# A change to a kernel

A Trainium2 kernel in raw Bass. Each change is traced through the code before it is run; then its result is given, and at the end why.

## The inputs

The reference program's inputs, by name, type and shape:

~~~text
x: float32 [32, 32, 512]
cond_128: float32 [32, 128]
fside_S_0: float32 [32]
L0_cond_weight: float32 [32, 8, 9]
L0_cond_c_weight: float32 [32, 128]
L0_ffn_w_gate: float32 [8, 170, 64]
L0_ffn_w_up: float32 [8, 170, 64]
L0_ffn_w_down: float32 [8, 64, 170]
L1_cond_W0: float32 [128, 128]
L1_cond_b0: float32 [128]
L1_cond_W1: float32 [128, 128]
L1_cond_b1: float32 [128]
L1_cond_W2: float32 [128, 8]
L1_cond_b2: float32 [8]
L1_cond_weight: float32 [8, 32, 32, 1]
L1_cond_bias_k: float32 [8, 32]
L1_ffn_gate_w: float32 [32, 512]
L1_ffn_expert_w: float32 [32, 512, 512]
L1_ffn_expert_b: float32 [32, 512]
~~~

## The kernel

This version passes the check below. Parts that the changes do not touch are left out, as marked.

~~~python
import concourse.bass as bass
from concourse import mybir
from contextlib import ExitStack
F32 = mybir.dt.float32
F32R = mybir.dt.float32r
BF16 = mybir.dt.bfloat16
I32 = mybir.dt.int32
U32 = mybir.dt.uint32
ALU = mybir.AluOpType
ACT = mybir.ActivationFunctionType
AX = mybir.AxisListType
P = 128
NB, CH, D = 32, 32, 512
TOK = NB * CH
NT = TOK // P
NPT = P // CH
R = D // P
TAPS = 9
QW = P + 2
OCT = 8
IN8, HID8, OUT8 = D // OCT, 170, D // OCT
OB = P // OCT
HC = -(-HID8 // OB)
HALF = TOK // 2
TPH = NT // 2
BW = HC * IN8
KC = 8
E = 32
DC = D // P
U = 8
EARLY = 3
LAG = 3
XU = 2
G0 = E // U
CHUNKS = TOK // P
XMAX = 16
PADROW = 1 << 20
C_ID, C_IO, C_MK, C_TRI, C_THR, C_ONE = 0, 128, 160, 164, 196, 204
CF_W = C_ONE + P
B_UP, B_ONE = 0, P
CB_W = 2 * P
def build_adaln_ffn(nc, a):
    ctx = ExitStack()
    with ctx:
        def dram(name, shape, dt):
            return nc.dram_tensor(name, shape, dt, kind="Internal").ap()
        y_tab = dram("y_tab", (TOK, D), F32)
        slots = dram("slots", ((CHUNKS + 1) * P * E, 4), I32)
        picked = dram("picked", (2 * TOK, D), F32)
        slots_v = slots.rearrange("(c p e) w -> c p e w", p=P, e=E)
        cur = [-(-nc.sbuf_base // 32) * 32]
        def region(size):
            at = cur[0]
            cur[0] += -(-size // 32) * 32
            assert cur[0] <= nc.sbuf_usable_end, (cur[0], nc.sbuf_usable_end)
            return at
        def put(name, shape, dt, at):
            return nc.alloc_sbuf_tensor_at(name, shape, dt, offset=at)
        def own(name, shape, dt):
            n = 4 if dt != BF16 else 2
            for s in shape[1:]:
                n *= s
            return put(name, shape, dt, region(n))
        class Cursor:
            def __init__(self, at, size):
                self.at, self.end = at, at + size
            def put(self, name, shape, dt):
                n = 4 if dt != BF16 else 2
                for s in shape[1:]:
                    n *= s
                t = put(name, shape, dt, self.at)
                self.at += -(-n // 32) * 32
                assert self.at <= self.end, name
                return t
        MB = R * HC * P * 4
        YB = R * TOK * 4
        r_m = region(2 * MB)
        mg = put("mg", [P, R, HC, P], F32R, r_m)
        mu = put("mu", [P, R, HC, P], F32R, r_m + MB)
        r_y = region(2 * YB)
        y0hi = put("y0hi", [P, R, TOK], F32R, r_y)
        y0lo = put("y0lo", [P, R, TOK], F32R, r_y + YB)
        md = own("md", [P, HC, D], F32R)
        r_h = region(2 * HC * HALF * 4)
        hhi = put("hhi", [P, HC, HALF], F32R, r_h)
        hlo = put("hlo", [P, HC, HALF], F32R, r_h + HC * HALF * 4)
        acc = own("acc", [P, NT, D], F32)
        r_w = region(EARLY * DC * D * 4)
        r_t = region(4 * D * 4)
        stmp = put("stmp", [P, 2, D], F32, r_t)
        htmp = put("htmp", [P, 2, D], F32, r_t + 2 * D * 4)
# ... lines 92 to 110 left out
        tern = put("tern", [P, 3, BW], BF16, r_t)
        low = put("low", [P, BW], F32, r_t + 3 * BW * 2)
        convt = put("convt", [P, 2, R, P], F32, r_yr)
        ex = Cursor(r_m, 2 * MB)
        wring = [put(f"wring{i}", [P, DC, D], F32, r_w + i * DC * D * 4) for i in range(EARLY)]
        wring += [ex.put(f"wring{i}", [P, DC, D], F32) for i in range(EARLY, U)]
        eh = Cursor(r_h, 2 * HC * HALF * 4)
        yg = [eh.put(f"yg{i}", [P, D], F32) for i in range(U)]
        xT = [eh.put(f"xT{i}", [P, DC, P], F32) for i in range(2)]
        res = [eh.put(f"res{i}", [P, D], F32) for i in range(U)]
        fin = put("fin", [P, 2, NT, D], F32, r_y)
        cf = own("cf", [P, CF_W], F32)
        cbf = own("cbf", [P, CB_W], BF16)
        eb = own("eb", [E, D], F32)
        bd = own("bd", [P, NT, P], F32)
        gwt = own("gwt", [P, DC, E], F32)
        rec = own("rec", [P, NT, 2, 4], I32)
        rect = [own(f"rect{i}", [P, 4], I32) for i in range(U)]
        amat = own("amat", [P, NT, E], BF16)
        b01 = own("b01", [P, 2], F32)
        rows = own("rows", [1, CH + KC], F32)
# ... lines 132 to 146 left out
        junk = own("junk", [P, E], F32)
# ... lines 148 to 153 left out
        before = own("before", [E, XMAX], F32)
        lst = own("lst", [1, 2 * XMAX + 1 + XMAX], F32)
        todo = own("todo", [1, 2 * XMAX + 1], I32)
        bank = [ctx.enter_context(nc.psum_tensor(f"bank{i}", [P, 512], F32)) for i in range(8)]
        CONV = bank[0:2]
        CBB = bank[2:4]
        PG, PU = bank[2:4], bank[5:7]
        PD = (bank[4], bank[7])
        G, UU, DN = bank[0:2], bank[2:4], bank[5:7]
        BY, BT = bank[4], bank[7]
        XT, RS = bank[0:2], bank[2:4]
        def sem(name):
            return ctx.enter_context(nc.semaphore(name))
        consts_in, conds_in, base_in, rest_in = (sem(s) for s in ("consts_in", "conds_in", "base_in", "rest_in"))
        xp_in = [sem(f"xp_in{g}") for g in range(NT)]
        acc_in = sem("acc_in")
        pads_in = sem("pads_in")
        w_in = [sem(f"w_in{u}") for u in range(U)]
        dve_chain, act_chain = sem("dve_chain"), sem("act_chain")
        ctx_mm, diag_done, cb_mm, cb_done = (sem(s) for s in ("ctx_mm", "diag_done", "cb_mm", "cb_done"))
        h1_mm, h1_done, h2_mm, h2_done = (sem(s) for s in ("h1_mm", "h1_done", "h2_mm", "h2_done"))
# ... lines 175 to 178 left out
        conv_mm, convt_done, y0hi_done, y0lo_done = (sem(s) for s in ("conv_mm", "convt_done", "y0hi_done", "y0lo_done"))
        g_mm, u_mm, silu_done, h_done, hhi_done, hlo_done = (sem(s) for s in ("g_mm", "u_mm", "silu_done", "h_done", "hhi_done", "hlo_done"))
# ... lines 181 to 183 left out
        gap_done, th_done, choice_done, pos_mm, slots_done, combt_done, eb_mm, acc2_done = (
            sem(s) for s in ("gap_done", "th_done", "choice_done", "pos_mm", "slots_done", "combt_done", "eb_mm", "acc2_done"))
        recs_out = sem("recs_out")
        cnt_mm, more_done, incl_mm, before_done, list_mm, todo_done = (
            sem(s) for s in ("cnt_mm", "more_done", "incl_mm", "before_done", "list_mm", "todo_done"))
        rec_in = [sem(f"rec_in{u}") for u in range(U)]
        yg_in = [sem(f"yg_in{u}") for u in range(U)]
        res_out = [sem(f"res_out{u}") for u in range(U)]
        yg_zero, pool_steps = sem("yg_zero"), sem("pool_steps")
        xt_mm, xt_done, r_mm, res_done = (sem(s) for s in ("xt_mm", "xt_done", "r_mm", "res_done"))
        fin_in = [sem(f"fin_in{j}") for j in range(NT)]
        out_done, out_stored = sem("out_done"), sem("out_stored")
        ident = cf[:, C_ID:C_ID + P]
        iota = cf[:, C_IO:C_IO + E]
        bmask = cf[:, C_MK:C_MK + NPT]
        ones = cf[:, C_ONE:C_ONE + P]
        NCONST, NCOND, NREST = 5, 11, 5
        block = ctx.enter_context(nc.Block())
        def down_parts(g):
            return () if g < 2 else (g - 2,) if g < NT - 1 else range(NT - 3, OCT)
        @block.sync
        def _(sp):
            sp.dma_start(cond[:], a["condT"]).then_inc(conds_in, 16)
            sp.dma_start(cwt[:], a["cwT"]).then_inc(conds_in, 16)
            sp.dma_start(rows[:], a["rows"]).then_inc(conds_in, 16)
            sp.dma_start(cf[:], a["cf"]).then_inc(consts_in, 16)
            sp.dma_start(xp[:, 0:NPT], a["xp"][:, 0:NPT]).then_inc(xp_in[0], 16)
            sp.dma_start(base[:], a["base"]).then_inc(base_in, 16)
            for g in range(1, NT):
                sp.dma_start(xp[:, NPT * g:NPT * (g + 1)], a["xp"][:, NPT * g:NPT * (g + 1)]).then_inc(xp_in[g], 16)
            sp.dma_start(acc[:], a["x"].rearrange("(j p) d -> p j d", p=P)).then_inc(acc_in, 16)
            sp.dma_start(slots.rearrange("(p n) w -> p (n w)", p=P), a["pads"].to_broadcast([P, a["pads"].shape[1]])).then_inc(pads_in, 16)
            def load_w(e, u):
                sp.dma_start(wring[u][:], a["w"][bass.ds(e, 1)].rearrange("a p c d -> p (a c) d")).then_inc(w_in[u], 16)
            for u in range(EARLY):
                load_w(u, u)
            def store_y(j):
                sp.wait_ge(y_done, j + 1)
                sp.dma_start(y_tab[P * j:P * (j + 1)], yv[:, j % 2]).then_inc(y_stored[j % 2], 16)
            for j in range(TPH):
                store_y(j)
            sp.wait_ge(u_mm, 2 * HC)
            sp.wait_ge(g_mm, 2 * HC)
            for u in range(EARLY, U):
                load_w(u, u)
            for j in range(TPH, NT):
                store_y(j)
            def load_rec(chunk, e, u):
                sp.dma_start(rect[u][:], slots_v[bass.ds(chunk, 1), :, bass.ds(e, 1), :].rearrange("c p e w -> (c p) (e w)")).then_inc(rec_in[u], 16)
            sp.wait_ge(recs_out, 2 * NT * 16)
            for u in range(U):
                load_rec(0, u, u)
            with sp.Fori(1, G0) as g:
                for u in range(U):
                    sp.wait_ge(r_mm, g * U + (u - U + 1))
                    load_w(g * U + u, u)
                    sp.wait_ge(res_out[u], g * 16)
                    load_rec(0, g * U + u, u)
            sp.wait_ge(todo_done, 1)
            bodies = sp.value_load(todo[0:1, 2 * XMAX:2 * XMAX + 1], min_val=0, max_val=XMAX // XU)
            with sp.If(bodies > 0):
                with sp.Fori(0, bodies) as g:
                    for u in range(XU):
                        e = sp.value_load(todo[0:1, bass.ds(g * XU + u, 1)], min_val=0, max_val=E - 1)
                        c = sp.value_load(todo[0:1, bass.ds(g * XU + (u + XMAX), 1)], min_val=0, max_val=CHUNKS)
                        sp.wait_ge(r_mm, g * XU + (E + u - XU + 1))
                        load_w(e, u)
                        sp.wait_ge(res_out[u], g * 16 + G0 * 16)
                        load_rec(c, e, u)
            for u in range(U):
                sp.wait_ge(res_out[u], bodies * 16 + G0 * 16 if u < XU else G0 * 16)
                if u < XU:
                    sp.nop()
            for j in range(NT):
                for k in range(2):
                    sp.dma_start(fin[:, k, j], picked[(k * NT + j) * P:(k * NT + j + 1) * P]).then_inc(fin_in[j], 16)
            for j in range(NT):
                sp.wait_ge(out_done, j + 1)
                sp.dma_start(a["out"][P * j:P * (j + 1)], acc[:, j]).then_inc(out_stored, 16)
            sp.wait_ge(out_stored, NT * 16)
        @block.gpsimd
        def _(pool):
            for g in range(NT):
                pool.wait_ge(y0hi_done, g + 1)
                nc.gpsimd.tensor_tensor(y0lo[:, :, P * g:P * (g + 1)], convt[:, g % 2], y0hi[:, :, P * g:P * (g + 1)].bitcast(F32), ALU.subtract).then_inc(y0lo_done, 1)
            pool.wait_ge(pads_in, 16)
            pool.wait_ge(rest_in, NREST * 16)
            for j in range(NT):
                pool.wait_ge(slots_done, j + 1)
                for k in range(2):
                    pool.indirect_dma_start(out=slots, out_offset=bass.IndirectOffsetOnAxis(ap=sid[:, j, k:k + 1], axis=0),
                                            in_=rec[:, j, k], in_offset=None).then_inc(recs_out, 16)
            pool.wait_ge(d_mm, NT)
            for u in range(U):
                nc.gpsimd.memset(yg[u][:], 0.0).then_inc(yg_zero, 1)
            pool.wait_ge(yg_zero, U)
            for i in range(2):
                pool.wait_ge(y_stored[i], NT // 2 * 16)
            last_token, last_row = pool.to_reg(TOK - 1), pool.to_reg(2 * TOK - 1)
            def gather(g, u, used=None):
                pool.wait_ge(rec_in[u], (g + 1) * 16)
                if used is not None:
                    pool.wait_ge(xt_mm, used)
                pool.sem_inc(pool_steps, 1)
                pool.indirect_dma_start(out=yg[u][:], out_offset=None, in_=y_tab,
                                        in_offset=bass.IndirectOffsetOnAxis(ap=rect[u][:, 0:1].bitcast(U32), axis=0),
                                        bounds_check=last_token, oob_is_err=False).then_inc(yg_in[u], 16)
            def scatter(i, u):
                pool.wait_ge(res_done, i + 1)
                pool.sem_inc(pool_steps, 1)
                pool.indirect_dma_start(out=picked, out_offset=bass.IndirectOffsetOnAxis(ap=rect[u][:, 1:2].bitcast(U32), axis=0),
                                        in_=res[u][:], in_offset=None,
                                        bounds_check=last_row, oob_is_err=False).then_inc(res_out[u], 16)
            for u in range(U):
                gather(0, u)
                if u >= LAG:
                    scatter(u - LAG, u - LAG)
            with pool.Fori(1, G0) as g:
                for u in range(U):
                    gather(g, u, g * U + (u - U + 1))
                    scatter(g * U + (u - LAG), (u - LAG) % U)
            for t in range(E - LAG, E):
                scatter(t, t % U)
            pool.wait_ge(todo_done, 1)
            bodies = pool.value_load(todo[0:1, 2 * XMAX:2 * XMAX + 1], min_val=0, max_val=XMAX // XU)
            with pool.If(bodies > 0):
                with pool.Fori(0, bodies) as g:
                    for u in range(XU):
                        gather(g + G0, u, g * XU + (E + u - XU + 1))
                    for u in range(XU):
                        scatter(g * XU + (E + u), u)
        @block.scalar
        def _(act):
            chain = [0]
            def link(ins):
                chain[0] += 1
                ins.then_inc(act_chain, 1)
                act.wait_ge(act_chain, chain[0])
# ... lines 322 to 342 left out
            def conv_hi(g):
                act.wait_ge(convt_done, g + 1)
                nc.scalar.activation(y0hi[:, :, P * g:P * (g + 1)], convt[:, g % 2], ACT.Copy).then_inc(y0hi_done, 1)
            def gate_table(k):
                act.wait_ge(pg_mm, k + 1)
                for h_ in range(2):
                    v = nc.scalar.activation(mg[:, 2 * h_:2 * h_ + 2, :, OB * k:OB * (k + 1)],
                                             PG[h_][:, 0:BW // 2].rearrange("p (r c o) -> p r c o", r=2, o=OB), ACT.Copy)
                v.then_inc(pg_done, 1)
# ... lines 352 to 365 left out
            def silu(n):
                act.wait_ge(g_mm, n + 1)
                if n >= 2:
                    act.wait_ge(h_done, n - 1)
                nc.scalar.activation(stmp[:, n % 2], G[n % 2][:], ACT.Silu, scale=wsc[:, 0:1]).then_inc(silu_done, 1)
            def hid_hi(n):
                act.wait_ge(h_done, n + 1)
                nc.scalar.activation(hhi[:, n % HC], htmp[:, n % 2], ACT.Copy).then_inc(hhi_done, 1)
            def y_evac(j):
                act.wait_ge(y_mm, j + 1)
                if j == 0:
                    act.wait_ge(y0lo_done, NT)
                if j >= 2:
                    act.wait_ge(y_stored[j % 2], j // 2 * 16)
                    act.wait_ge(yt_mm, j - 1)
                nc.scalar.activation(yv[:, j % 2], BY[:], ACT.Identity, bias=aggb[:, j:j + 1]).then_inc(y_done, 1)
            def yt_evac(j):
                act.wait_ge(yt_mm, j + 1)
                if j >= 1:
                    act.wait_ge(lg_mm, j)
                nc.scalar.activation(yT[:].rearrange("p c t -> p (c t)"), BT[:], ACT.Copy).then_inc(yt_done, 1)
            def weight_tanh(j):
                act.wait_ge(gap_done, j + 1)
                nc.scalar.activation(th[:], gap[:], ACT.Tanh, scale=0.5).then_inc(th_done, 1)
# ... lines 390 to 407 left out
                    y_evac(j)
                    yt_evac(j)
                    weight_tanh(j)
            def evac(i, g, u, first=False):
                act.wait_ge(rec_in[u], (g + 1) * 16)
                act.wait_ge(r_mm, i + 1)
                if not first:
                    act.wait_ge(res_out[u], g * 16)
                nc.scalar.activation(res[u][:], RS[u % 2][:], ACT.Copy, scale=rect[u][:, 2:3].bitcast(F32)).then_inc(res_done, 1)
            for u in range(U):
                evac(u, 0, u, True)
            with act.Fori(1, G0) as g:
                for u in range(U):
                    evac(g * U + u, g, u)
            act.wait_ge(todo_done, 1)
            bodies = act.value_load(todo[0:1, 2 * XMAX:2 * XMAX + 1], min_val=0, max_val=XMAX // XU)
            with act.If(bodies > 0):
                with act.Fori(0, bodies) as g:
                    for u in range(XU):
                        evac(g * XU + (E + u), g + G0, u)
        @block.vector
        def _(dve):
            chain = [0]
            def link(ins):
                chain[0] += 1
                ins.then_inc(dve_chain, 1)
                dve.wait_ge(dve_chain, chain[0])
            dve.wait_ge(consts_in, NCONST * 16)
            dve.wait_ge(ctx_mm, 1)
            nc.vector.tensor_tensor(diag[:], BT[0:NB, 0:CH].unsqueeze(1).to_broadcast([NB, NB, CH]),
                                    ident[0:NB, 0:NB].unsqueeze(2).to_broadcast([NB, NB, CH]), ALU.mult).then_inc(diag_done, 1)
            dve.wait_ge(scale_mm, 1)
            nc.vector.tensor_scalar(wsc[:], BT[:, 32:35], 1.0 / (OCT * HID8 * IN8), None, ALU.mult).then_inc(dve_chain, 1)
# ... lines 441 to 447 left out
            def quantize(m):
                link(nc.vector.tensor_scalar(low[:], base[:, m], nthr[:, m:m + 1], None, ALU.is_lt))
                nc.vector.scalar_tensor_tensor(tern[:, m], base[:, m], thr[:, m:m + 1], low[:], ALU.is_gt, ALU.subtract).then_inc(tern_done, 1)
                dve.wait_ge(tern_done, m + 1)
# ... lines 452 to 498 left out
            def hid_lo(n):
                dve.wait_ge(hhi_done, n + 1)
                nc.vector.tensor_tensor(hlo[:, n % HC], htmp[:, n % 2], hhi[:, n % HC].bitcast(F32), ALU.subtract).then_inc(hlo_done, 1)
            def acc_evac(j):
                if j == 0:
                    dve.wait_ge(acc_in, 16)
                dve.wait_ge(d_mm, j + 1)
                nc.vector.scalar_tensor_tensor(acc[:, j], DN[j % 2][:], sud[:, 0:1], acc[:, j], ALU.mult, ALU.add).then_inc(acc_done, 1)
# ... lines 507 to 528 left out
            def add_bias(j):
                dve.wait_ge(eb_mm, j + 1)
                nc.vector.tensor_tensor(acc[:, j], acc[:, j], BT[:], ALU.add).then_inc(acc2_done, 1)
# ... lines 532 to 558 left out
            def xt_evac(i, u, first=False):
                dve.wait_ge(xt_mm, i + 1)
                if not first:
                    dve.wait_ge(r_mm, i - 1)
                nc.vector.tensor_copy(xT[u % 2][:].rearrange("p c t -> p (c t)"), XT[u % 2][:]).then_inc(xt_done, 1)
# ... lines 564 to 566 left out
            link(nc.vector.tensor_copy(cnt[:], BY[0:E, 0:1]))
            nc.vector.tensor_scalar(junk[0:E, 0:8], cf[0:E, C_THR:C_THR + 8], cnt[:, 0:1], 0.0, ALU.is_lt, ALU.add, accum_out=more[:]).then_inc(more_done, 1)
            dve.wait_ge(incl_mm, 1)
            link(nc.vector.tensor_copy(incl[:], BY[0:E, 0:1]))
            nc.vector.tensor_scalar(before[:], iota[0:E, 0:XMAX], incl[:, 0:1], None, ALU.is_ge).then_inc(before_done, 1)
            dve.wait_ge(list_mm, 1)
            ends = lst[:, 2 * XMAX + 1:]
# ... lines 574 to 576 left out
            link(nc.vector.scalar_tensor_tensor(lst[:, XMAX:2 * XMAX], iota[0:1, 0:XMAX], 1.0, lst[:, XMAX:2 * XMAX], ALU.add, ALU.subtract))
            link(nc.vector.scalar_tensor_tensor(junk[0:1, 0:XMAX], ends, float(CHUNKS), lst[:, XMAX:2 * XMAX], ALU.mult, ALU.max))
            link(nc.vector.tensor_copy(lst[:, XMAX:2 * XMAX], junk[0:1, 0:XMAX]))
            link(nc.vector.tensor_scalar(junk[0:1, 0:XMAX // XU], cf[0:1, C_IO:C_IO + XMAX:XU], lst[:, 2 * XMAX:2 * XMAX + 1], 0.0, ALU.is_lt, ALU.add,
                                         accum_out=lg[0:1, 0:1]))
            nc.vector.tensor_copy(todo[:, 2 * XMAX:2 * XMAX + 1], lg[0:1, 0:1]).then_inc(dve_chain, 1)
            chain[0] += 1
            link(nc.vector.tensor_copy(todo[:, 0:2 * XMAX], lst[:, 0:2 * XMAX]))
            nc.vector.engine_nop().then_inc(todo_done, 1)
            for u in range(2, U):
                xt_evac(u, u)
            with dve.Fori(1, G0) as g:
                for u in range(U):
                    xt_evac(g * U + u, u)
            bodies = dve.value_load(todo[0:1, 2 * XMAX:2 * XMAX + 1], min_val=0, max_val=XMAX // XU)
            with dve.If(bodies > 0):
                with dve.Fori(0, bodies) as g:
                    for u in range(XU):
                        xt_evac(g * XU + (E + u), u)
            for j in range(NT):
                dve.wait_ge(fin_in[j], 32)
                link(nc.vector.tensor_tensor(acc[:, j], acc[:, j], fin[:, 0, j], ALU.add))
                nc.vector.tensor_tensor(acc[:, j], acc[:, j], fin[:, 1, j], ALU.add).then_inc(out_done, 1)
        @block.tensor
        def _(pe):
            mm = nc.tensor.matmul
            pe.wait_ge(conds_in, NCOND * 16)
            pe.wait_ge(consts_in, NCONST * 16)
            mm(BT[0:NB, 0:CH], cond[:], cwt[:], start=True, stop=False)
            mm(BT[0:NB, 0:CH], ones[0:1, 0:NB], rows[:, 0:CH], start=False, stop=True).then_inc(ctx_mm, 1)
            mm(BY[:, 0:NB], w0s[:], cond[:], start=True, stop=True).then_inc(h1_mm, 1)
            pe.wait_ge(diag_done, 1)
            for h_ in range(2):
# ... lines 610 to 667 left out
            def layer2_y(j):
                pe.wait_ge(acc_done, j + 1)
                if j >= 1:
                    pe.wait_ge(slots_done, j)
                mm(BY[:], bd[:, j], acc[:, j], start=True, stop=True).then_inc(y_mm, 1)
# ... lines 673 to 679 left out
            def layer2_logits(j):
                pe.wait_ge(yt_done, j + 1)
                for c in range(DC):
                    v = mm(BY[:, 0:E], yT[:, c], gwt[:, c], start=(c == 0), stop=(c == DC - 1))
                v.then_inc(lg_mm, 1)
# ... lines 685 to 690 left out
            def layer2_bias(j):
                pe.wait_ge(combt_done, j + 1)
                mm(BT[:], combT[:], eb[:], start=True, stop=True).then_inc(eb_mm, 1)
            layer2 = (layer2_y, layer2_yt, layer2_logits, layer2_positions, layer2_bias)
            def down(j, steps):
                half, t = divmod(j, TPH)
                if j >= 2:
                    pe.wait_ge(acc_done, j - 1)
                for c in range(HC):
                    if t == 0:
                        pe.wait_ge(hhi_done, half * HC + c + 1)
                        pe.wait_ge(hlo_done, half * HC + c + 1)
                    for part, h in enumerate((hhi, hlo)):
                        v = mm(DN[j % 2][:], h[:, c, P * t:P * (t + 1)], md[:, c], start=(c == 0 and part == 0), stop=(c == HC - 1 and part == 1))
                    if steps and c % 2 == 1:
                        layer2[c // 2](j - 1)
                v.then_inc(d_mm, 1)
# ... lines 708 to 714 left out
                    down(half * TPH + t, t >= 1)
            for step in layer2:
                step(NT - 1)
            def transposes(g, u, i, first=False):
                pe.wait_ge(yg_in[u], (g + 1) * 16)
                if not first:
                    pe.wait_ge(xt_done, i - 1)
                for c in range(DC):
                    v = nc.tensor.transpose(XT[u % 2][:, P * c:P * (c + 1)], yg[u][:, P * c:P * (c + 1)], ident)
                v.then_inc(xt_mm, 1)
            def product(g, u, i, first=False):
                pe.wait_ge(xt_done, i + 1)
                pe.wait_ge(w_in[u], (g + 1) * 16)
                if not first:
                    pe.wait_ge(res_done, i - 1)
                for c in range(DC):
                    v = mm(RS[u % 2][:], xT[u % 2][:, c], wring[u][:, c], start=(c == 0), stop=(c == DC - 1))
                v.then_inc(r_mm, 1)
            transposes(0, 0, 0, True)
            for j in range(NT):
                v = mm(BY[0:E, 0:1], amat[:, j], cbf[:, B_ONE:B_ONE + 1], start=(j == 0), stop=(j == NT - 1))
            v.then_inc(cnt_mm, 1)
            transposes(0, 1, 1, True)
            product(0, 0, 0, True)
            pe.wait_ge(more_done, 1)
            mm(BY[0:E, 0:1], cf[0:E, C_TRI:C_TRI + E], more[:], start=True, stop=True).then_inc(incl_mm, 1)
            pe.wait_ge(before_done, 1)
            mm(BY[0:1, 0:XMAX], ones[0:E, 0:1], before[:], start=True, stop=True)
            mm(BY[0:1, XMAX:2 * XMAX], more[:], before[:], start=True, stop=True)
            mm(BY[0:1, 2 * XMAX:2 * XMAX + 1], more[:], ones[0:E, 0:1], start=True, stop=True).then_inc(list_mm, 1)
            for u in range(2, U):
                transposes(0, u, u)
                product(0, u - 1, u - 1, u - 1 < 2)
            with pe.Fori(1, G0) as g:
                for u in range(U):
                    transposes(g, u, g * U + u)
                    if u == 0:
                        product(g - 1, U - 1, g * U - 1)
                    else:
                        product(g, u - 1, g * U + (u - 1))
            product(G0 - 1, U - 1, E - 1)
            pe.wait_ge(todo_done, 1)
            bodies = pe.value_load(todo[0:1, 2 * XMAX:2 * XMAX + 1], min_val=0, max_val=XMAX // XU)
            with pe.If(bodies > 0):
                with pe.Fori(0, bodies) as g:
                    for u in range(XU):
                        transposes(g + G0, u, g * XU + (E + u))
                    for u in range(XU):
                        product(g + G0, u, g * XU + (E + u))
def layouts(i):
    import numpy as np
    f = np.float32
# ... lines 767 to 784 left out
    def hidden_pad(w, axis):
        shape = list(w.shape)
        shape[axis] = HC * OB
        p = np.zeros(shape, f)
        p[tuple(slice(0, n) for n in w.shape)] = w
        return p
# ... lines 791 to 802 left out
    out["wrep"] = np.tile(i["L1_cond_weight"][..., 0].transpose(2, 1, 0), (NPT, 1, 1))
    out["bkr"] = np.tile(i["L1_cond_bias_k"].T, (NPT, 1))
# ... lines 805 to 807 left out
    def bf16_bits(v):
        return (np.ascontiguousarray(v).view(np.uint32) >> 16).astype(np.uint16)
# ... lines 810 to 813 left out
    S = np.zeros((OCT, OCT, OCT), f)
    S[0, 0, 0] = 1
    for n in range(1, OCT):
        S[0, n, n] = S[n, 0, n] = 1
        S[n, n, 0] = -1
# ... lines 819 to 829 left out
    cf = np.zeros((P, CF_W), f)
# ... lines 831 to 840 left out
    rec = np.zeros((P, NT, 2, 4), np.int32)
    tok = np.arange(TOK).reshape(NT, P).T
    rec[:, :, :, 0] = tok[:, :, None]
    rec[:, :, :, 1] = tok[:, :, None] + np.array([0, TOK])
    out["rec"] = rec
    pads = np.zeros(((CHUNKS + 1) * E, 4), np.int32)
    pads[:, 0:2] = PADROW
    out["pads"] = pads.reshape(1, -1)
    return {k: np.ascontiguousarray(v) for k, v in out.items()}
def kernel(**inputs):
    import numpy as np
    import concourse.bacc as bacc
    from concourse.bass_utils import run_bass_kernel_spmd
    arrays = layouts({k: np.asarray(v) for k, v in inputs.items()})
    nc = bacc.Bacc("TRN2", target_bir_lowering=False, num_devices=1)
    a = {k: nc.dram_tensor(f"in_{k}", v.shape, mybir.dt.from_np(v.dtype), kind="ExternalInput").ap() for k, v in arrays.items()}
    a["out"] = nc.dram_tensor("out", (TOK, D), F32, kind="ExternalOutput").ap()
    build_adaln_ffn(nc, a)
    r = run_bass_kernel_spmd(nc, [{f"in_{k}": v for k, v in arrays.items()}], core_ids=[0])
    return r.results[0]["out"].reshape(NB, CH, D)
~~~

## The check

Each version is built for the chip and then run in the instruction-level simulator with its race detector on. The run must end, and the outputs must be finite and agree with the reference within bounds. A version can fail by a data race, a semaphore race, a deadlock, NaN or inf, wrong values, a read of memory that it has not written, or a refusal by the build. The simulator fills memory that was never written with NaN and refuses most reads of bytes that still belong to an earlier tile.

## Change 1, to the kernel above

~~~diff
--- before.py
+++ after.py
@@ -27,11 +27,13 @@
 KC = 8
 E = 32
 DC = D // P
-U = 8
+ONCE = 2
+U = 10
+NBUF = U + ONCE
 EARLY = 3
 LAG = 3
 XU = 2
-G0 = E // U
+G0 = (E - ONCE) // U
 CHUNKS = TOK // P
 XMAX = 16
 PADROW = 1 << 20
@@ -46,7 +48,6 @@
             return nc.dram_tensor(name, shape, dt, kind="Internal").ap()
         y_tab = dram("y_tab", (TOK, D), F32)
         slots = dram("slots", ((CHUNKS + 1) * P * E, 4), I32)
-        picked = dram("picked", (2 * TOK, D), F32)
         slots_v = slots.rearrange("(c p e) w -> c p e w", p=P, e=E)
         cur = [-(-nc.sbuf_base // 32) * 32]
         def region(size):
@@ -74,18 +75,18 @@
                 return t
         MB = R * HC * P * 4
         YB = R * TOK * 4
+        r_w = region(EARLY * DC * D * 4)
         r_m = region(2 * MB)
         mg = put("mg", [P, R, HC, P], F32R, r_m)
         mu = put("mu", [P, R, HC, P], F32R, r_m + MB)
         r_y = region(2 * YB)
         y0hi = put("y0hi", [P, R, TOK], F32R, r_y)
         y0lo = put("y0lo", [P, R, TOK], F32R, r_y + YB)
-        md = own("md", [P, HC, D], F32R)
         r_h = region(2 * HC * HALF * 4)
         hhi = put("hhi", [P, HC, HALF], F32R, r_h)
         hlo = put("hlo", [P, HC, HALF], F32R, r_h + HC * HALF * 4)
+        md = own("md", [P, HC, D], F32R)
         acc = own("acc", [P, NT, D], F32)
-        r_w = region(EARLY * DC * D * 4)
         r_t = region(4 * D * 4)
         stmp = put("stmp", [P, 2, D], F32, r_t)
         htmp = put("htmp", [P, 2, D], F32, r_t + 2 * D * 4)
@@ -111,21 +112,20 @@
         tern = put("tern", [P, 3, BW], BF16, r_t)
         low = put("low", [P, BW], F32, r_t + 3 * BW * 2)
         convt = put("convt", [P, 2, R, P], F32, r_yr)
-        ex = Cursor(r_m, 2 * MB)
-        wring = [put(f"wring{i}", [P, DC, D], F32, r_w + i * DC * D * 4) for i in range(EARLY)]
-        wring += [ex.put(f"wring{i}", [P, DC, D], F32) for i in range(EARLY, U)]
-        eh = Cursor(r_h, 2 * HC * HALF * 4)
-        yg = [eh.put(f"yg{i}", [P, D], F32) for i in range(U)]
+        ex = Cursor(r_w, EARLY * DC * D * 4 + 2 * MB + 2 * YB)
+        early = [ex.put(f"wbuf{i}", [P, DC, D], F32) for i in range(NBUF)]
+        wbuf = early[ONCE:] + early[:ONCE]
+        eh = Cursor(r_h, 2 * HC * HALF * 4 + HC * D * 4)
+        yg = [eh.put(f"yg{i}", [P, D], F32) for i in range(NBUF)]
         xT = [eh.put(f"xT{i}", [P, DC, P], F32) for i in range(2)]
-        res = [eh.put(f"res{i}", [P, D], F32) for i in range(U)]
-        fin = put("fin", [P, 2, NT, D], F32, r_y)
+        res = [eh.put(f"res{i}", [P, D], F32) for i in range(NBUF)]
         cf = own("cf", [P, CF_W], F32)
         cbf = own("cbf", [P, CB_W], BF16)
         eb = own("eb", [E, D], F32)
         bd = own("bd", [P, NT, P], F32)
         gwt = own("gwt", [P, DC, E], F32)
         rec = own("rec", [P, NT, 2, 4], I32)
-        rect = [own(f"rect{i}", [P, 4], I32) for i in range(U)]
+        rect = own("rect", [P, NBUF, 4], I32)
         amat = own("amat", [P, NT, E], BF16)
         b01 = own("b01", [P, 2], F32)
         rows = own("rows", [1, CH + KC], F32)
@@ -168,7 +168,7 @@
         xp_in = [sem(f"xp_in{g}") for g in range(NT)]
         acc_in = sem("acc_in")
         pads_in = sem("pads_in")
-        w_in = [sem(f"w_in{u}") for u in range(U)]
+        w_in = [sem(f"w_in{b}") for b in range(NBUF)]
         dve_chain, act_chain = sem("dve_chain"), sem("act_chain")
         ctx_mm, diag_done, cb_mm, cb_done = (sem(s) for s in ("ctx_mm", "diag_done", "cb_mm", "cb_done"))
         h1_mm, h1_done, h2_mm, h2_done = (sem(s) for s in ("h1_mm", "h1_done", "h2_mm", "h2_done"))
@@ -186,13 +186,12 @@
         recs_out = sem("recs_out")
         cnt_mm, more_done, incl_mm, before_done, list_mm, todo_done = (
             sem(s) for s in ("cnt_mm", "more_done", "incl_mm", "before_done", "list_mm", "todo_done"))
-        rec_in = [sem(f"rec_in{u}") for u in range(U)]
-        yg_in = [sem(f"yg_in{u}") for u in range(U)]
-        res_out = [sem(f"res_out{u}") for u in range(U)]
+        rec_in = [sem(f"rec_in{b}") for b in range(NBUF)]
+        yg_in = [sem(f"yg_in{b}") for b in range(NBUF)]
+        res_out = sem("res_out")
         yg_zero, pool_steps = sem("yg_zero"), sem("pool_steps")
         xt_mm, xt_done, r_mm, res_done = (sem(s) for s in ("xt_mm", "xt_done", "r_mm", "res_done"))
-        fin_in = [sem(f"fin_in{j}") for j in range(NT)]
-        out_done, out_stored = sem("out_done"), sem("out_stored")
+        out_base = sem("out_base")
         ident = cf[:, C_ID:C_ID + P]
         iota = cf[:, C_IO:C_IO + E]
         bmask = cf[:, C_MK:C_MK + NPT]
@@ -201,6 +200,8 @@
         block = ctx.enter_context(nc.Block())
         def down_parts(g):
             return () if g < 2 else (g - 2,) if g < NT - 1 else range(NT - 3, OCT)
+        def first_buffer(t):
+            return U + t if t < ONCE else t - ONCE
         @block.sync
         def _(sp):
             sp.dma_start(cond[:], a["condT"]).then_inc(conds_in, 16)
@@ -212,55 +213,62 @@
             for g in range(1, NT):
                 sp.dma_start(xp[:, NPT * g:NPT * (g + 1)], a["xp"][:, NPT * g:NPT * (g + 1)]).then_inc(xp_in[g], 16)
             sp.dma_start(acc[:], a["x"].rearrange("(j p) d -> p j d", p=P)).then_inc(acc_in, 16)
-            sp.dma_start(slots.rearrange("(p n) w -> p (n w)", p=P), a["pads"].to_broadcast([P, a["pads"].shape[1]])).then_inc(pads_in, 16)
-            def load_w(e, u):
-                sp.dma_start(wring[u][:], a["w"][bass.ds(e, 1)].rearrange("a p c d -> p (a c) d")).then_inc(w_in[u], 16)
-            for u in range(EARLY):
-                load_w(u, u)
+            sp.dma_start(slots.rearrange("(c p e) w -> p c (e w)", p=P, e=E),
+                         a["pads"].unsqueeze(1).to_broadcast([P, CHUNKS + 1, 4 * E])).then_inc(pads_in, 16)
+            def load_w(e, b):
+                sp.dma_start(wbuf[b][:], a["w"][bass.ds(e, 1)].rearrange("a p c d -> p (a c) d")).then_inc(w_in[b], 16)
+            def load_rec(chunk, e, b):
+                sp.dma_start(rect[:, b], slots_v[bass.ds(chunk, 1), :, bass.ds(e, 1), :].rearrange("c p e w -> (c p) (e w)")).then_inc(rec_in[b], 16)
+            for t in range(EARLY):
+                load_w(t, first_buffer(t))
             def store_y(j):
                 sp.wait_ge(y_done, j + 1)
                 sp.dma_start(y_tab[P * j:P * (j + 1)], yv[:, j % 2]).then_inc(y_stored[j % 2], 16)
-            for j in range(TPH):
+            def store_base(j):
+                sp.wait_ge(acc2_done, j + 1)
+                sp.dma_start(a["out"][P * j:P * (j + 1)], acc[:, j]).then_inc(out_base, 16)
+            for j in range(NT):
+                if j == TPH:
+                    sp.wait_ge(u_mm, 2 * HC)
+                    sp.wait_ge(g_mm, 2 * HC)
+                    for t in range(EARLY, NBUF):
+                        load_w(t, first_buffer(t))
                 store_y(j)
-            sp.wait_ge(u_mm, 2 * HC)
-            sp.wait_ge(g_mm, 2 * HC)
-            for u in range(EARLY, U):
-                load_w(u, u)
-            for j in range(TPH, NT):
-                store_y(j)
-            def load_rec(chunk, e, u):
-                sp.dma_start(rect[u][:], slots_v[bass.ds(chunk, 1), :, bass.ds(e, 1), :].rearrange("c p e w -> (c p) (e w)")).then_inc(rec_in[u], 16)
+                if j >= 1:
+                    store_base(j - 1)
+            store_base(NT - 1)
+            sp.dma_start(a["out"][TOK:TOK + P], acc[:, 0]).then_inc(out_base, 16)
             sp.wait_ge(recs_out, 2 * NT * 16)
-            for u in range(U):
-                load_rec(0, u, u)
+            for t in range(NBUF):
+                load_rec(0, t, first_buffer(t))
             with sp.Fori(1, G0) as g:
                 for u in range(U):
-                    sp.wait_ge(r_mm, g * U + (u - U + 1))
-                    load_w(g * U + u, u)
-                    sp.wait_ge(res_out[u], g * 16)
-                    load_rec(0, g * U + u, u)
+                    sp.wait_ge(r_mm, g * U + (ONCE + u - U + 1))
+                    load_w(g * U + (ONCE + u), u)
+                    sp.wait_ge(res_out, g * (16 * U) + 16 * (ONCE + u - U + 1))
+                    load_rec(0, g * U + (ONCE + u), u)
             sp.wait_ge(todo_done, 1)
-            bodies = sp.value_load(todo[0:1, 2 * XMAX:2 * XMAX + 1], min_val=0, max_val=XMAX // XU)
+            bodies = sp.value_load(todo[0:1, 2 * XMAX:2 * XMAX + 1], min_val=0, max_val=XMAX // XU - 1)
+            for u in range(XU):
+                e = sp.value_load(todo[0:1, u:u + 1], min_val=0, max_val=E - 1)
+                c = sp.value_load(todo[0:1, XMAX + u:XMAX + u + 1], min_val=0, max_val=CHUNKS)
+                sp.wait_ge(r_mm, E + u - U + 1)
+                load_w(e, u)
+                sp.wait_ge(res_out, 16 * (E + u - U + 1))
+                load_rec(c, e, u)
             with sp.If(bodies > 0):
-                with sp.Fori(0, bodies) as g:
+                with sp.Fori(1, bodies + 1) as g:
                     for u in range(XU):
                         e = sp.value_load(todo[0:1, bass.ds(g * XU + u, 1)], min_val=0, max_val=E - 1)
                         c = sp.value_load(todo[0:1, bass.ds(g * XU + (u + XMAX), 1)], min_val=0, max_val=CHUNKS)
                         sp.wait_ge(r_mm, g * XU + (E + u - XU + 1))
                         load_w(e, u)
-                        sp.wait_ge(res_out[u], g * 16 + G0 * 16)
+                        sp.wait_ge(res_out, g * (16 * XU) + 16 * (E + u - XU + 1))
                         load_rec(c, e, u)
-            for u in range(U):
-                sp.wait_ge(res_out[u], bodies * 16 + G0 * 16 if u < XU else G0 * 16)
-                if u < XU:
-                    sp.nop()
-            for j in range(NT):
-                for k in range(2):
-                    sp.dma_start(fin[:, k, j], picked[(k * NT + j) * P:(k * NT + j + 1) * P]).then_inc(fin_in[j], 16)
-            for j in range(NT):
-                sp.wait_ge(out_done, j + 1)
-                sp.dma_start(a["out"][P * j:P * (j + 1)], acc[:, j]).then_inc(out_stored, 16)
-            sp.wait_ge(out_stored, NT * 16)
+            sp.wait_ge(res_out, bodies * (16 * XU) + 16 * (E + XU))
+            sp.nop()
+            sp.wait_ge(out_base, 16 * (NT + 1))
+            sp.nop()
         @block.gpsimd
         def _(pool):
             for g in range(NT):
@@ -274,42 +282,49 @@
                     pool.indirect_dma_start(out=slots, out_offset=bass.IndirectOffsetOnAxis(ap=sid[:, j, k:k + 1], axis=0),
                                             in_=rec[:, j, k], in_offset=None).then_inc(recs_out, 16)
             pool.wait_ge(d_mm, NT)
-            for u in range(U):
-                nc.gpsimd.memset(yg[u][:], 0.0).then_inc(yg_zero, 1)
-            pool.wait_ge(yg_zero, U)
+            for b in range(NBUF):
+                nc.gpsimd.memset(yg[b][:], 0.0).then_inc(yg_zero, 1)
+            pool.wait_ge(yg_zero, NBUF)
             for i in range(2):
                 pool.wait_ge(y_stored[i], NT // 2 * 16)
-            last_token, last_row = pool.to_reg(TOK - 1), pool.to_reg(2 * TOK - 1)
-            def gather(g, u, used=None):
-                pool.wait_ge(rec_in[u], (g + 1) * 16)
+            last_token, last_row = pool.to_reg(TOK - 1), pool.to_reg(TOK + P - 1)
+            def gather(n, b, used=None):
+                pool.wait_ge(rec_in[b], n * 16)
                 if used is not None:
                     pool.wait_ge(xt_mm, used)
                 pool.sem_inc(pool_steps, 1)
-                pool.indirect_dma_start(out=yg[u][:], out_offset=None, in_=y_tab,
-                                        in_offset=bass.IndirectOffsetOnAxis(ap=rect[u][:, 0:1].bitcast(U32), axis=0),
-                                        bounds_check=last_token, oob_is_err=False).then_inc(yg_in[u], 16)
-            def scatter(i, u):
-                pool.wait_ge(res_done, i + 1)
+                pool.indirect_dma_start(out=yg[b][:], out_offset=None, in_=y_tab,
+                                        in_offset=bass.IndirectOffsetOnAxis(ap=rect[:, b, 0:1].bitcast(U32), axis=0),
+                                        bounds_check=last_token, oob_is_err=False).then_inc(yg_in[b], 16)
+            def scatter(t, b):
+                pool.wait_ge(res_done, t + 1)
+                if not (isinstance(t, int) and t == 0):
+                    pool.wait_ge(res_out, t * 16)
                 pool.sem_inc(pool_steps, 1)
-                pool.indirect_dma_start(out=picked, out_offset=bass.IndirectOffsetOnAxis(ap=rect[u][:, 1:2].bitcast(U32), axis=0),
-                                        in_=res[u][:], in_offset=None,
-                                        bounds_check=last_row, oob_is_err=False).then_inc(res_out[u], 16)
-            for u in range(U):
-                gather(0, u)
-                if u >= LAG:
-                    scatter(u - LAG, u - LAG)
+                pool.indirect_dma_start(out=a["out"], out_offset=bass.IndirectOffsetOnAxis(ap=rect[:, b, 1:2].bitcast(U32), axis=0),
+                                        in_=res[b][:], in_offset=None, compute_op=ALU.add,
+                                        bounds_check=last_row).then_inc(res_out, 16)
+            for t in range(NBUF):
+                gather(1, first_buffer(t))
+                if t == LAG:
+                    pool.wait_ge(out_base, 16 * (NT + 1))
+                if t >= LAG:
+                    scatter(t - LAG, first_buffer(t - LAG))
             with pool.Fori(1, G0) as g:
                 for u in range(U):
-                    gather(g, u, g * U + (u - U + 1))
-                    scatter(g * U + (u - LAG), (u - LAG) % U)
-            for t in range(E - LAG, E):
-                scatter(t, t % U)
+                    gather(g + 1, u, g * U + (ONCE + u - U + 1))
+                    scatter(g * U + (ONCE + u - LAG), (u - LAG) % U)
+            for u in range(XU):
+                gather(G0 + 1, u, E + u - U + 1)
+                scatter(E + u - LAG, (E + u - LAG - ONCE) % U)
+            for t in range(E + XU - LAG, E + XU):
+                scatter(t, (t - ONCE) % U)
             pool.wait_ge(todo_done, 1)
-            bodies = pool.value_load(todo[0:1, 2 * XMAX:2 * XMAX + 1], min_val=0, max_val=XMAX // XU)
+            bodies = pool.value_load(todo[0:1, 2 * XMAX:2 * XMAX + 1], min_val=0, max_val=XMAX // XU - 1)
             with pool.If(bodies > 0):
-                with pool.Fori(0, bodies) as g:
+                with pool.Fori(1, bodies + 1) as g:
                     for u in range(XU):
-                        gather(g + G0, u, g * XU + (E + u - XU + 1))
+                        gather(g + (G0 + 1), u, g * XU + (E + u - XU + 1))
                     for u in range(XU):
                         scatter(g * XU + (E + u), u)
         @block.scalar
@@ -408,23 +423,25 @@
                     y_evac(j)
                     yt_evac(j)
                     weight_tanh(j)
-            def evac(i, g, u, first=False):
-                act.wait_ge(rec_in[u], (g + 1) * 16)
-                act.wait_ge(r_mm, i + 1)
-                if not first:
-                    act.wait_ge(res_out[u], g * 16)
-                nc.scalar.activation(res[u][:], RS[u % 2][:], ACT.Copy, scale=rect[u][:, 2:3].bitcast(F32)).then_inc(res_done, 1)
-            for u in range(U):
-                evac(u, 0, u, True)
+            def evac(t, n, b, scattered=None):
+                act.wait_ge(rec_in[b], n * 16)
+                act.wait_ge(r_mm, t + 1)
+                if scattered is not None:
+                    act.wait_ge(res_out, scattered)
+                nc.scalar.activation(res[b][:], RS[b % 2][:], ACT.Copy, scale=rect[:, b, 2:3].bitcast(F32)).then_inc(res_done, 1)
+            for t in range(NBUF):
+                evac(t, 1, first_buffer(t))
             with act.Fori(1, G0) as g:
                 for u in range(U):
-                    evac(g * U + u, g, u)
+                    evac(g * U + (ONCE + u), g + 1, u, g * (16 * U) + 16 * (ONCE + u - U + 1))
+            for u in range(XU):
+                evac(E + u, G0 + 1, u, 16 * (E + u - U + 1))
             act.wait_ge(todo_done, 1)
-            bodies = act.value_load(todo[0:1, 2 * XMAX:2 * XMAX + 1], min_val=0, max_val=XMAX // XU)
+            bodies = act.value_load(todo[0:1, 2 * XMAX:2 * XMAX + 1], min_val=0, max_val=XMAX // XU - 1)
             with act.If(bodies > 0):
-                with act.Fori(0, bodies) as g:
+                with act.Fori(1, bodies + 1) as g:
                     for u in range(XU):
-                        evac(g * XU + (E + u), g + G0, u)
+                        evac(g * XU + (E + u), g + (G0 + 1), u, g * (16 * XU) + 16 * (E + u - XU + 1))
         @block.vector
         def _(dve):
             chain = [0]
@@ -577,26 +594,24 @@
             link(nc.vector.scalar_tensor_tensor(lst[:, XMAX:2 * XMAX], iota[0:1, 0:XMAX], 1.0, lst[:, XMAX:2 * XMAX], ALU.add, ALU.subtract))
             link(nc.vector.scalar_tensor_tensor(junk[0:1, 0:XMAX], ends, float(CHUNKS), lst[:, XMAX:2 * XMAX], ALU.mult, ALU.max))
             link(nc.vector.tensor_copy(lst[:, XMAX:2 * XMAX], junk[0:1, 0:XMAX]))
-            link(nc.vector.tensor_scalar(junk[0:1, 0:XMAX // XU], cf[0:1, C_IO:C_IO + XMAX:XU], lst[:, 2 * XMAX:2 * XMAX + 1], 0.0, ALU.is_lt, ALU.add,
+            link(nc.vector.tensor_scalar(junk[0:1, 0:XMAX // XU - 1], cf[0:1, C_IO + XU:C_IO + XMAX:XU], lst[:, 2 * XMAX:2 * XMAX + 1], 0.0, ALU.is_lt, ALU.add,
                                          accum_out=lg[0:1, 0:1]))
             nc.vector.tensor_copy(todo[:, 2 * XMAX:2 * XMAX + 1], lg[0:1, 0:1]).then_inc(dve_chain, 1)
             chain[0] += 1
             link(nc.vector.tensor_copy(todo[:, 0:2 * XMAX], lst[:, 0:2 * XMAX]))
             nc.vector.engine_nop().then_inc(todo_done, 1)
-            for u in range(2, U):
-                xt_evac(u, u)
+            for t in range(2, NBUF):
+                xt_evac(t, t)
             with dve.Fori(1, G0) as g:
                 for u in range(U):
-                    xt_evac(g * U + u, u)
-            bodies = dve.value_load(todo[0:1, 2 * XMAX:2 * XMAX + 1], min_val=0, max_val=XMAX // XU)
+                    xt_evac(g * U + (ONCE + u), u)
+            for u in range(XU):
+                xt_evac(E + u, u)
+            bodies = dve.value_load(todo[0:1, 2 * XMAX:2 * XMAX + 1], min_val=0, max_val=XMAX // XU - 1)
             with dve.If(bodies > 0):
-                with dve.Fori(0, bodies) as g:
+                with dve.Fori(1, bodies + 1) as g:
                     for u in range(XU):
                         xt_evac(g * XU + (E + u), u)
-            for j in range(NT):
-                dve.wait_ge(fin_in[j], 32)
-                link(nc.vector.tensor_tensor(acc[:, j], acc[:, j], fin[:, 0, j], ALU.add))
-                nc.vector.tensor_tensor(acc[:, j], acc[:, j], fin[:, 1, j], ALU.add).then_inc(out_done, 1)
         @block.tensor
         def _(pe):
             mm = nc.tensor.matmul
@@ -715,52 +730,55 @@
                     down(half * TPH + t, t >= 1)
             for step in layer2:
                 step(NT - 1)
-            def transposes(g, u, i, first=False):
-                pe.wait_ge(yg_in[u], (g + 1) * 16)
+            def transposes(t, n, b, first=False):
+                pe.wait_ge(yg_in[b], n * 16)
                 if not first:
-                    pe.wait_ge(xt_done, i - 1)
+                    pe.wait_ge(xt_done, t - 1)
                 for c in range(DC):
-                    v = nc.tensor.transpose(XT[u % 2][:, P * c:P * (c + 1)], yg[u][:, P * c:P * (c + 1)], ident)
+                    v = nc.tensor.transpose(XT[b % 2][:, P * c:P * (c + 1)], yg[b][:, P * c:P * (c + 1)], ident)
                 v.then_inc(xt_mm, 1)
-            def product(g, u, i, first=False):
-                pe.wait_ge(xt_done, i + 1)
-                pe.wait_ge(w_in[u], (g + 1) * 16)
+            def product(t, n, b, first=False):
+                pe.wait_ge(xt_done, t + 1)
+                pe.wait_ge(w_in[b], n * 16)
                 if not first:
-                    pe.wait_ge(res_done, i - 1)
+                    pe.wait_ge(res_done, t - 1)
                 for c in range(DC):
-                    v = mm(RS[u % 2][:], xT[u % 2][:, c], wring[u][:, c], start=(c == 0), stop=(c == DC - 1))
+                    v = mm(RS[b % 2][:], xT[b % 2][:, c], wbuf[b][:, c], start=(c == 0), stop=(c == DC - 1))
                 v.then_inc(r_mm, 1)
-            transposes(0, 0, 0, True)
+            transposes(0, 1, first_buffer(0), True)
             for j in range(NT):
                 v = mm(BY[0:E, 0:1], amat[:, j], cbf[:, B_ONE:B_ONE + 1], start=(j == 0), stop=(j == NT - 1))
             v.then_inc(cnt_mm, 1)
-            transposes(0, 1, 1, True)
-            product(0, 0, 0, True)
+            transposes(1, 1, first_buffer(1), True)
+            product(0, 1, first_buffer(0), True)
             pe.wait_ge(more_done, 1)
             mm(BY[0:E, 0:1], cf[0:E, C_TRI:C_TRI + E], more[:], start=True, stop=True).then_inc(incl_mm, 1)
             pe.wait_ge(before_done, 1)
             mm(BY[0:1, 0:XMAX], ones[0:E, 0:1], before[:], start=True, stop=True)
             mm(BY[0:1, XMAX:2 * XMAX], more[:], before[:], start=True, stop=True)
             mm(BY[0:1, 2 * XMAX:2 * XMAX + 1], more[:], ones[0:E, 0:1], start=True, stop=True).then_inc(list_mm, 1)
-            for u in range(2, U):
-                transposes(0, u, u)
-                product(0, u - 1, u - 1, u - 1 < 2)
+            for t in range(2, NBUF):
+                transposes(t, 1, first_buffer(t))
+                product(t - 1, 1, first_buffer(t - 1), t - 1 < 2)
             with pe.Fori(1, G0) as g:
                 for u in range(U):
-                    transposes(g, u, g * U + u)
+                    transposes(g * U + (ONCE + u), g + 1, u)
                     if u == 0:
-                        product(g - 1, U - 1, g * U - 1)
+                        product(g * U + (ONCE - 1), g, U - 1)
                     else:
-                        product(g, u - 1, g * U + (u - 1))
-            product(G0 - 1, U - 1, E - 1)
+                        product(g * U + (ONCE + u - 1), g + 1, u - 1)
+            for u in range(XU):
+                transposes(E + u, G0 + 1, u)
+                product(E + u - 1, G0 + min(u, 1), (u - 1) % U)
+            product(E + XU - 1, G0 + 1, XU - 1)
             pe.wait_ge(todo_done, 1)
-            bodies = pe.value_load(todo[0:1, 2 * XMAX:2 * XMAX + 1], min_val=0, max_val=XMAX // XU)
+            bodies = pe.value_load(todo[0:1, 2 * XMAX:2 * XMAX + 1], min_val=0, max_val=XMAX // XU - 1)
             with pe.If(bodies > 0):
-                with pe.Fori(0, bodies) as g:
+                with pe.Fori(1, bodies + 1) as g:
                     for u in range(XU):
-                        transposes(g + G0, u, g * XU + (E + u))
+                        transposes(g * XU + (E + u), g + (G0 + 1), u)
                     for u in range(XU):
-                        product(g + G0, u, g * XU + (E + u))
+                        product(g * XU + (E + u), g + (G0 + 1), u)
 def layouts(i):
     import numpy as np
     f = np.float32
@@ -841,11 +859,12 @@
     rec = np.zeros((P, NT, 2, 4), np.int32)
     tok = np.arange(TOK).reshape(NT, P).T
     rec[:, :, :, 0] = tok[:, :, None]
-    rec[:, :, :, 1] = tok[:, :, None] + np.array([0, TOK])
+    rec[:, :, :, 1] = tok[:, :, None]
     out["rec"] = rec
-    pads = np.zeros(((CHUNKS + 1) * E, 4), np.int32)
-    pads[:, 0:2] = PADROW
-    out["pads"] = pads.reshape(1, -1)
+    pads = np.zeros((P, E, 4), np.int32)
+    pads[:, :, 0] = PADROW
+    pads[:, :, 1] = TOK + np.arange(P)[:, None]
+    out["pads"] = pads.reshape(P, E * 4)
     return {k: np.ascontiguousarray(v) for k, v in out.items()}
 def kernel(**inputs):
     import numpy as np
@@ -854,7 +873,7 @@
     arrays = layouts({k: np.asarray(v) for k, v in inputs.items()})
     nc = bacc.Bacc("TRN2", target_bir_lowering=False, num_devices=1)
     a = {k: nc.dram_tensor(f"in_{k}", v.shape, mybir.dt.from_np(v.dtype), kind="ExternalInput").ap() for k, v in arrays.items()}
-    a["out"] = nc.dram_tensor("out", (TOK, D), F32, kind="ExternalOutput").ap()
+    a["out"] = nc.dram_tensor("out", (TOK + P, D), F32, kind="ExternalOutput").ap()
     build_adaln_ffn(nc, a)
     r = run_bass_kernel_spmd(nc, [{f"in_{k}": v for k, v in arrays.items()}], core_ids=[0])
-    return r.results[0]["out"].reshape(NB, CH, D)
+    return r.results[0]["out"][0:TOK].reshape(NB, CH, D)
~~~

### Trace

1. Hunks in order.
- Constants: ONCE 2, U 10, NBUF 12, G0 = (32-2)//10 = 3.
- `picked` and `fin` go. The regions are reordered r_w, r_m, r_y, r_h, md, acc. The weight buffers `wbuf` run over r_w+r_m+r_y, and `yg`, `xT`, `res` run over r_h+md.
- `rect` becomes one [P, 12, 4] tensor. `w_in`, `rec_in`, `yg_in` become 12 each, `res_out` one semaphore, `out_base` is new.
- sync: pads per partition, base stores of `acc` to `out`, an unconditional round of XU, then the dynamic loop from 1.
- gpsimd: the scatter adds into `out`, one at a time.
- scalar, vector, tensor: renumbered by t; the final vector adds go.
- layouts/kernel: row word is the token, pad rows are TOK+p, `out` has TOK+P rows.
- Partly left out: choose, conv, conv_evac, down_table, hidden, layer2_positions, layer2_yt, layouts, place, table, up_table, weigh.

2. Bytes per partition. HC = 11, MB = 4·11·128·4 = 22528, YB = 16384. The `ex` span is 24576+45056+32768 = 102400, and 12 weight buffers of 8192 take 98304. All three sizes are multiples of 32, so the regions are contiguous. The `eh` span is 45056+22528 = 67584; yg takes 24576, xT 4096, res 24576, together 53248. Both fit. `rect` shrinks from 256 to 192 bytes, so the overall total does not grow.

3. Does the rotation match the early loads? `wbuf = early[ONCE:] + early[:ONCE]` makes wbuf[10] = early[0], wbuf[11] = early[1], wbuf[0] = early[2]. `first_buffer` gives t=0→10, 1→11, 2→0, so the three early loads stay in r_w. t=3..11 land in early[3..11], over mg/mu and y0hi/y0lo. Those loads stand behind `sp.wait_ge(u_mm, 2 * HC)` and `sp.wait_ge(g_mm, 2 * HC)`, which is all 22 groups of each kind. The tables and y0 feed these products; the body of `hidden` is not printed. Pool's reads of y0hi end in `y0lo_done`, which also precedes `y_evac(0)` and thereby store_y(0), which SP has already waited for. r_y is free by then.

4. Does `res` overwrite md too early? res[8] starts at 28672+16384 = 45056, exactly md's start. The first result, t=0, goes to res[10], inside md. It waits `act.wait_ge(r_mm, 1)`; that product needs xt_done, a transpose, yg_in, and a gather issued after `pool.wait_ge(d_mm, NT)`. Every down product has then read md. yg's memsets over hhi/hlo stand behind the same wait.

5. Trip numbers. The prologue is t=0..11 with n=1. Fori g=1: t = 12+u, n=2. g=2: t = 22..31, n=3. The fixed round is t=32,33 on buffers 0,1 with n=4. Dynamic g=1: t=34,35, n=5. Each buffer's semaphores reach 16n with one load at a time.

6. Reuse waits. At t=12 (u=0), SP waits r_mm ≥ 10+(2-9) = 3, so product 2, the prior user of buffer 0, is done; res_out ≥ 160-112 = 48, three scatters. Middle, t=27 (g=2,u=5): r_mm ≥ 18, prior user t=17. Fixed round: 23+u, prior users 22 and 23. Dynamic g=1: r_mm ≥ 33 and res_out ≥ 32+16·31 = 528 = 16·33, prior user t=32. Scalar uses the same res_out values, and gather's xt_mm values follow the same count.

7. Can the shared `res_out` be met by a mix of increments? The Trainium skill's DMA page warns that two DMAs in flight on one semaphore make a partial count ambiguous. `pool.wait_ge(res_out, t * 16)` precedes every scatter except t=0, so one scatter is in flight at most. Every value above identifies finished scatters. The question closes.

8. Buffer of each scatter. Prologue t=0..8 use first_buffer. Fori g=1: u=0 is t=9, buffer (0-3)%10 = 7 = first_buffer(9); u=2 is t=11, buffer 9; u=3 is t=12, buffer 0. Fixed round: t=29,30 on 7,8; tail t=31,32,33 on 9,0,1. All agree.

9. Tensor order. g=1,u=0: product(11, 1, 9), matching first_buffer(11)=9. Fixed round: product(31, 3, 9), product(32, 4, 0), then product(33, 4, 1). The parity of b equals that of t everywhere, so XT, RS and xT alternate. The unprinted first two `xt_evac` calls are unchanged lines; `range(2, NBUF)` continues from 2.

10. Can the base stores deadlock SP? store_base(j-1) follows store_y(j), which needs layer2_y(j). Tensor issues the bias of j-1 before that in the visible layer2 order. store_base(3) follows the weight wait at j=4, and ACT's need for store_y(3) is already served. Pool waits for `out_base` after gather(3); SP reaches those nine stores before it waits for recs_out, and pool issued those record scatters earlier. No cycle. acc is not written after add_bias, so the base is final.

11. Accumulating scatter. The skill says accumulate is SWDGE only, and this one is issued from gpsimd. It also says that destination indices must be unique in one DMA and that any other access to the bytes must wait. Real records of one expert are distinct tokens if the two choices differ. Pads give TOK+p, distinct per partition; pad rows of `slots` come from `"(c p e) w -> p c (e w)"`, shape [128, 9, 128], against a source broadcast to the same shape. Two experts of one token are separated by step 7. Base writes, including rows TOK..TOK+127, are complete at out_base = 144 = 16·9. Maximum index 1151 equals `last_row`, so the dropped `oob_is_err` is not exercised.

12. Pad values. Word 0 is PADROW, beyond `last_token`, so the gather skips it; yg holds zero from the memset or older finite rows. Word 2 is 0, so the added row is zero and finite.

13. Fixed round with no overflow. With total = 0, `ends` is presumably 1, giving chunk max(8, i+1) = 8, the all-pad chunk. The expert would be a count of 32 unless clamped; those lines are left out. An odd total already read one such entry in the old loop, whose value_load had the same E-1 limit, so the list was laid out for it. This stays a residual risk.

14. Body count. The scan is over 2,4,..,14, seven values, into junk[0:7]: total 3 gives 1, total 2 gives 0, total 16 gives 7. Dynamic index reaches 7·2+1 = 15, and 31 with XMAX. The final wait is bodies·32+544, matching 34+2·bodies scatters.

15. Dynamic deadlock check: body gathers t and t+1 need scatters t-2 and t-1, both issued earlier. In the Fori, gather(t) needs scatter t-10 while scatters up to t-4 are issued. Both progress.

16. No failure follows from the printed lines. The riskiest new access is the read-modify-write of `a["out"]`, closed by `pool.wait_ge(out_base, 16 * (NT + 1))` and `pool.wait_ge(res_out, t * 16)`. What remains is unprinted clamping and placement. The forecast is a pass.

Verdict before the run: it passes the check (chance of passing: 80 in 100).

### Result

The version passed the check.

## Why change 1 passed

A near version failed with a data race:

~~~text
RaceCondition: Single-core race (core 0)
WRITE(y0hi_51) without proper synchronization with prior op WRITE(wbuf10_93) that updates w_in10 to 16, but this WRITE only waited on w_in10 >= 0. The prior op is SDMA packets on HWDGE queue of SP (qSPDynamicHW) engines 0,1,2,3,4,5,6,7,8,9,10,11,12,13,14,15 (#15 on engine 0).
Prior Instruction I-174 :  SP DMACopy out=[dt.float32@wbuf10_93_set:[[2048, 128], [1, 2048]]] in=[dt.float32@in_w_set:[[2048, 128], [1, 2048]]] queue=qSPDynamicHW mode=Copy oob_is_err=True cce_op=AluOpType.bypass single_packet=False ant_dge_precooked=True  update:S[w_in10]+=16
[cut]
~~~

From that version to this one:

~~~diff
--- before.py
+++ after.py
@@ -114,5 +114,6 @@
         convt = put("convt", [P, 2, R, P], F32, r_yr)
         ex = Cursor(r_w, EARLY * DC * D * 4 + 2 * MB + 2 * YB)
-        wbuf = [ex.put(f"wbuf{i}", [P, DC, D], F32) for i in range(NBUF)]
+        early = [ex.put(f"wbuf{i}", [P, DC, D], F32) for i in range(NBUF)]
+        wbuf = early[ONCE:] + early[:ONCE]
         eh = Cursor(r_h, 2 * HC * HALF * 4 + HC * D * 4)
         yg = [eh.put(f"yg{i}", [P, D], F32) for i in range(NBUF)]
@@ -265,6 +266,7 @@
                         sp.wait_ge(res_out, g * (16 * XU) + 16 * (E + u - XU + 1))
                         load_rec(c, e, u)
+            sp.wait_ge(res_out, bodies * (16 * XU) + 16 * (E + XU))
+            sp.nop()
             sp.wait_ge(out_base, 16 * (NT + 1))
-            sp.wait_ge(res_out, bodies * (16 * XU) + 16 * (E + XU))
             sp.nop()
         @block.gpsimd
~~~

The place most easily broken is where the three ungated weight loads land. `for t in range(EARLY): load_w(t, first_buffer(t))` targets buffers 10, 11 and 0 and has no wait before it. The line `wbuf = early[ONCE:] + early[:ONCE]` makes these `early[0]`, `early[1]` and `early[2]`, which fill the 24576 bytes of `r_w`. The other nine loads, over `mg`/`mu` and `y0hi`/`y0lo`, follow SP's waits for `u_mm` and `g_mm` at `2 * HC` = 22.

The near version named the buffers in plain order. `wbuf[10]` then began at 10·8192 = 81920, and `r_y` begins at 24576+45056 = 69632. The load of t=0 thus covered bytes 12288 to 20480 of `r_y`: the end of `y0hi` and the start of `y0lo`. That is the pair in the message, `WRITE(wbuf10_93)` by I-174 and `WRITE(y0hi_51)`, which "only waited on w_in10 >= 0". By the same sums `wbuf[11]` lay wholly inside `y0lo` (not reported before the run stopped).

The deciding rule comes from the code and the message: a load issued without a wait must land in bytes that no earlier phase uses. In the kernel before the change, `wring[0]` to `wring[2]` were placed at `r_w` directly.

On a chip. No chip run of this version is shown, and a pass in the simulator leaves that open.

The trace in hindsight. The forecast was right. Step 3 decided it: it maps `first_buffer` through the rotated list and places t=0, 1, 2 in `r_w`, the fact that the near version lacks. Step 13 rested on left-out lines ("presumably 1", "unless clamped"). The pass settles that the entries read in the fixed round do no harm for the test's inputs; other routings are not run. It also settles, in the simulator, the order of the base stores and the accumulating scatters. Step 16 called the adds into `a["out"]` the riskiest access, while the near run broke at the early loads.

To carry over. When a change renumbers ring buffers laid over memory of an earlier phase, map each load issued before the gating wait through the new index to its byte range, and check that the range lies in bytes the earlier phase leaves alone.
